# A change to a kernel

A Trainium2 kernel in Tile for eight cores. Each change is traced through the code before it is run; then its result is given, and at the end why.

## The inputs

From the reference program:

~~~python
kernel_name = 'mk_macaron_d1_jaxref_r8_3975e0'
_drawn_inputs = setup_float32
def setup_float32(seed: int=0):
    np.random.seed(seed)
    _w = jnp.asarray
    def _L0_attn_setup():
        import jax, jax.numpy as jnp
        import numpy as np
        HEADS = 16
        KV_HEADS = 4
        DIM_HEAD = 128
        DIM = 256
        ROPE_BASE = 10000.0
        def rotate_half(t):
            t1, t2 = jnp.split(t, 2, axis=-1)
            return jnp.concatenate((-t2, t1), axis=-1)
        def apply_rotary(t, cos, sin):
            return t * cos + rotate_half(t) * sin
        key = jax.random.key(0)
        ks = jax.random.split(key, 6)
        b, n = (4, 128)
        s = 1.0 / np.sqrt(DIM)
        x = jax.random.normal(ks[0], (b, n, DIM), dtype=jnp.float32)
        Wq = jax.random.normal(ks[1], (DIM, HEADS * DIM_HEAD), dtype=jnp.float32) * s
        Wk = jax.random.normal(ks[2], (DIM, KV_HEADS * DIM_HEAD), dtype=jnp.float32) * s
        Wv = jax.random.normal(ks[3], (DIM, KV_HEADS * DIM_HEAD), dtype=jnp.float32) * s
        Wo = jax.random.normal(ks[4], (HEADS * DIM_HEAD, DIM), dtype=jnp.float32) * s
        head_scale = 1.0 + 0.02 * jax.random.normal(ks[5], (1, HEADS, 1, 1), dtype=jnp.float32)
        return {'x': x, 'Wq': Wq, 'Wk': Wk, 'Wv': Wv, 'Wo': Wo, 'head_scale': head_scale}
    _L0_attn_in = _L0_attn_setup()
    def _L0_ffn_setup():
        import jax, jax.numpy as jnp
        import numpy as np
        D_MODEL = 256
        D_EXPERT = 1024
        EPS = 1e-08
        def ternary_quant(w):
            scale = jnp.mean(jnp.abs(w)) + EPS
            q = jnp.clip(jnp.round(w / scale), -1.0, 1.0) * scale
            return w + jax.lax.stop_gradient(q - w)
        key = jax.random.key(0)
        k_x, k_up, k_gate, k_down = jax.random.split(key, 4)
        std_in = 1.0 / np.sqrt(D_MODEL)
        std_exp = 1.0 / np.sqrt(D_EXPERT)
        return {'x': jax.random.normal(k_x, (4, 256, D_MODEL), dtype=jnp.float32), 'W_up': jax.random.normal(k_up, (D_EXPERT, D_MODEL), dtype=jnp.float32) * std_in, 'W_gate': jax.random.normal(k_gate, (D_EXPERT, D_MODEL), dtype=jnp.float32) * std_in, 'W_down': jax.random.normal(k_down, (D_MODEL, D_EXPERT), dtype=jnp.float32) * std_exp}
    _L0_ffn_in = _L0_ffn_setup()
    _d = {'L0_attn_x': _L0_attn_in['x'], 'L0_attn_Wq': _L0_attn_in['Wq'], 'L0_attn_Wk': _L0_attn_in['Wk'], 'L0_attn_Wv': _L0_attn_in['Wv'], 'L0_attn_Wo': _L0_attn_in['Wo'], 'L0_attn_head_scale': _L0_attn_in['head_scale'], 'L0_ffn_W_up': _L0_ffn_in['W_up'], 'L0_ffn_W_gate': _L0_ffn_in['W_gate'], 'L0_ffn_W_down': _L0_ffn_in['W_down']}
    _x0 = _d['L0_attn_x']
    _d['L0_attn_x'] = jax.random.normal(jax.random.fold_in(jax.random.key(0), 1), (16, 256, 256), dtype=_x0.dtype)
    del _x0
    return _d
def setup_float32(seed=0):
    import zlib
    import numpy as np
    out = dict(_drawn_inputs(seed))
    spreads = {}
    factors = {}
    for name, (base, spread) in spreads.items():
        noise = np.random.default_rng([zlib.crc32(name.encode()), seed]).standard_normal(out[name].shape)
        drawn = base * np.exp(spread * noise) if base else spread * noise
        out[name] = jnp.asarray(drawn.astype(out[name].dtype))
    for name, factor in factors.items():
        out[name] = (out[name] * factor).astype(out[name].dtype)
    return out
def setup_inputs():
    return {k: jnp.asarray(v).astype(jnp.bfloat16) for k, v in setup_float32(0).items()}
~~~

## The kernel

This version passes the check below.

~~~python
import contextlib
import numpy as np
import concourse.bass as bass
import concourse.tile as tile
from concourse import mybir
from concourse.libnrt import TRN2_NUM_CORES_PER_NODE as NODE
from concourse.libnrt import PhysicalAddress, get_dma_mask_from_physical, logical_to_physical_core_id
BF = mybir.dt.bfloat16
F32 = mybir.dt.float32
ALU = mybir.AluOpType
ACTF = mybir.ActivationFunctionType
AX = mybir.AxisListType
def input_shard_spec():
    return {"L0_attn_x": (("core_a", "core_b", "hbm"), None, None)}
def kernel(tc, ins, outs):
    nc = tc.nc
    x = ins["L0_attn_x"]
    out = outs[0]
    PE, ACT, DVE, POOL, SP = nc.tensor, nc.scalar, nc.vector, nc.gpsimd, nc.sync
    import ml_dtypes
    pos = np.arange(256, dtype=np.float32)
    inv = (1.0 / 10000.0 ** (np.arange(0, 128, 2, dtype=np.float32) / 128.0)).astype(np.float32)
    ang = pos[None, :] * np.concatenate([inv, inv])[:, None]
    cs_np = np.stack([np.cos(ang), np.sin(ang)], axis=1).astype(ml_dtypes.bfloat16)
    cs_d = nc.inline_tensor(np.ascontiguousarray(cs_np), name="rope_cs")
    with (
        tc.sbuf_pool(name="const", bufs=1) as cp,
        tc.sbuf_pool(name="work", bufs=3) as wp,
        tc.psum_pool(name="psum", bufs=8) as pp,
    ):
        def ps(shape=(128, 512), dt=F32):
            return pp.tile(list(shape), dt, tag="ps", name="ps")
        x_sb = cp.tile([128, 4, 256], BF, name="x_sb")
        wnat = [cp.tile([128, 1024], BF, name=f"wnat{h}") for h in range(2)]
        wraw_g = cp.tile([128, 2, 1024], BF, name="wraw_g")
        wraw_d = cp.tile([128, 8, 256], BF, name="wraw_d")
        wq = cp.tile([128, 2, 2048], BF, name="wq")
        wk = cp.tile([128, 2, 512], BF, name="wk")
        wkn = cp.tile([128, 2, 512], BF, name="wkn")
        wv = cp.tile([128, 2, 512], BF, name="wv")
        wo = cp.tile([128, 16, 256], BF, name="wo")
        hs = cp.tile([128, 16], BF, name="hs")
        cs = cp.tile([128, 2, 256], BF, name="cs")
        ident = cp.tile([128, 128], BF, name="ident_sb")
        xv = x.rearrange("b (t p) d -> p (b t) d", p=128)
        def load_up(eng, h):
            eng.dma_start(out=wnat[h][:].rearrange("p (t d) -> p t d", t=4),
                          in_=ins["L0_ffn_W_up"][h * 512:(h + 1) * 512].rearrange("(t p) d -> p t d", p=128))
        SP.dma_start(out=x_sb[:, 0:2], in_=xv[:, 0:2])
        load_up(SP, 0)
        load_up(ACT, 1)
        SP.dma_start(out=x_sb[:, 2:4], in_=xv[:, 2:4])
        SP.dma_start(out=wraw_g[:], in_=ins["L0_ffn_W_gate"][:, :], transpose=True)
        SP.dma_start(out=wraw_d[:], in_=ins["L0_ffn_W_down"][:, :], transpose=True)
        SP.dma_start(out=cs[:], in_=cs_d[:, :, :])
        SP.dma_start(out=wkn[:], in_=ins["L0_attn_Wk"].rearrange("(t p) d -> p t d", p=128))
        SP.dma_start(out=wv[:], in_=ins["L0_attn_Wv"].rearrange("(t p) d -> p t d", p=128))
        SP.dma_start(out=hs[:], in_=ins["L0_attn_head_scale"].rearrange("a h b c -> a (h b c)").broadcast_to([128, 16]))
        SP.dma_start(out=wo[:], in_=ins["L0_attn_Wo"].rearrange("(t p) d -> p t d", p=128))
        for p in range(2):
            for k in range(2):
                for v in range(2):
                    SP.dma_start(out=wq[:, k, p * 1024:(p + 1) * 1024].rearrange("q (th s f) -> q th s f", th=8, s=2)[:, :, v, :],
                                 in_=ins["L0_attn_Wq"][k * 128:(k + 1) * 128, p * 1024 + v * 512:p * 1024 + (v + 1) * 512].rearrange("q (th f) -> q th f", th=8))
        POOL.memset(ident[:], 0.0)
        POOL.affine_select(out=ident[:], in_=ident[:], pattern=[[-1, 128]], compare_op=ALU.not_equal,
                           fill=1.0, base=0, channel_multiplier=1)
        nhalf = cp.tile([128, 4], F32, name="nhalf")
        POOL.memset(nhalf[:], -0.5)
        ones = cp.tile([128, 128], F32, name="ones")
        DVE.memset(ones[:], 1.0 / 262144.0)
        epsc = cp.tile([128, 1], F32, name="epsc")
        DVE.memset(epsc[:], 1e-8 * 2048.0)
        magic = cp.tile([128, 1], F32, name="magic")
        DVE.memset(magic[:], 192.0)
        one_col = cp.tile([128, 2], BF, name="one_col")
        DVE.memset(one_col[:], 1.0)
        tiny = cp.tile([128, 2], BF, name="tiny")
        DVE.memset(tiny[:], 0.0)
        warm = cp.tile([128, 512], BF, name="warm")
        DVE.memset(warm[:], 0.0)
        vaug = cp.tile([128, 4, 2, 2, 130], BF, name="vaug")
        POOL.memset(vaug[:, :, :, :, 128:130], 1.0)
        every = cp.tile([128, 4, 8, 256], BF, name="every")
        mine = cp.tile([128, 4, 256], BF, name="mine")
        scal = cp.tile([128, 3, 2], F32, name="scal")
        wT = [cp.tile([128, 2, 1024], BF, name="wuT"), cp.tile([128, 2, 1024], BF, name="wgT"),
              cp.tile([128, 8, 256], BF, name="wdT")]
        wacc = [cp.tile([128, 4], F32, name=f"wacc{m}") for m in range(3)]
        wraw = {}
        def w_src(m, h):
            if m == 0:
                return wnat[h][:]
            if m == 1:
                return wraw_g[:, h, :]
            return wraw_d[:, 4 * h:4 * h + 4, :].rearrange("p a b -> p (a b)")
        def w_abs(m, h, col, eng, lo=0, hi=1024):
            w = w_src(m, h)[:, lo:hi]
            if eng is ACT:
                junk = wp.tile([128, 1024], BF, name="junk", tag="osb", bufs=3)
                ACT.activation(junk[:, lo:hi], w, ACTF.Abs, accum_out=wacc[m][:, col:col + 1])
            else:
                DVE.tensor_reduce(wacc[m][:, col:col + 1], w, AX.X, ALU.add, apply_absolute_value=True)
        def w_trans(h):
            pt = ps([128, 2, 512], BF)
            for e in range(4):
                for k in range(2):
                    PE.transpose(pt[:, k, e * 128:(e + 1) * 128], wnat[h][:, e * 256 + k * 128:e * 256 + k * 128 + 128], ident[:])
            wraw[h] = pt
        wmask = {}
        def w_mask(m, h):
            a = wmask[m, h] = wp.tile([128, 1024], BF, name="wmask", tag="pT0_1")
            DVE.tensor_scalar(a[:].bitcast(mybir.dt.uint16), w_src(m, h).bitcast(mybir.dt.uint16), 0x7FFF, None, ALU.bitwise_and)
        def w_sum(m, hs, col):
            tot = ps([128, 1])
            for h in hs:
                for c in range(8):
                    PE.matmul(tot[:], wmask[m, h][:, c * 128:(c + 1) * 128], one_col[:, 0:1],
                              start=h == hs[0] and c == 0, stop=h == hs[-1] and c == 7)
            DVE.tensor_copy(wacc[m][:, col:col + 1], tot[:])
        wtot = {}
        def w_tot(m):
            wtot[m] = ps([128, 1])
            PE.matmul(wtot[m][:], ones[:], epsc[:], start=True, stop=False)
        def w_add(m, cols, last=False):
            for c in cols:
                PE.matmul(wtot[m][:], ones[:], wacc[m][:, c:c + 1], start=False, stop=last and c == cols[-1])
        def w_fin(m):
            DVE.reciprocal(scal[:, m, 1:2], wtot[m][:])
            DVE.tensor_copy(scal[:, m, 0:1], wtot[m][:])
        wz = {}
        def up_round(h, eng, lo=0, hi=512):
            z = wz[0, h, lo] = wp.tile([128, 2, 512], BF, name="zu", tag="oT", bufs=8)
            if eng is ACT:
                ACT.activation(z[:, :, 0:hi - lo], wraw[h][:, :, lo:hi], ACTF.Identity, bias=magic[:], scale=scal[:, 0, 1:2])
            else:
                DVE.tensor_scalar(z[:, :, 0:hi - lo], wraw[h][:, :, lo:hi], scal[:, 0, 1:2], 192.0, ALU.mult, ALU.add)
        def up_clip(h):
            for lo in (0, 256):
                z = wz[0, h, lo][:, :, 0:256]
                DVE.tensor_scalar(z, z, 192.0, 1.0, ALU.subtract, ALU.min)
            for lo in (0, 256):
                DVE.tensor_scalar(wT[0][:, :, h * 512 + lo:h * 512 + lo + 256], wz[0, h, lo][:, :, 0:256], -1.0, None, ALU.max)
        def w_round(m, h, eng):
            z = wz[m, h] = wp.tile([128, 1024], BF, name="z", tag="pT0_0")
            if eng is ACT:
                ACT.activation(z[:], w_src(m, h), ACTF.Identity, bias=magic[:], scale=scal[:, m, 1:2])
            else:
                eng.tensor_scalar(z[:], w_src(m, h), scal[:, m, 1:2], 192.0, ALU.mult, ALU.add)
        def w_clip(m, h):
            z = wz[m, h]
            DVE.tensor_scalar(z[:], z[:], 192.0, 1.0, ALU.subtract, ALU.min)
            dst = wT[1][:, h, :] if m == 1 else wT[2][:, 4 * h:4 * h + 4, :].rearrange("p a b -> p (a b)")
            DVE.tensor_scalar(dst, z[:], -1.0, None, ALU.max)
        cfin = cp.tile([128, 1], F32, name="cfin")
        pow_inst = []
        def ln_s(src, t, st=None):
            if st is None:
                st = wp.tile([128, 2, 6], F32, name="st")
            else:
                st = st[0]
            DVE.bn_stats(st[:, t, :], src[:, t, :])
            if t == 0:
                mv = wp.tile([128, 2, 2], F32, name="mv")
                DVE.bn_aggr(mv[:, 0, :], st[:, 0, :])
                st = (st, mv)
            return st
        def ln_a(src, st=None):
            if st is None:
                st = ln_s(src, 0)
                ln_s(src, 1, st)
            st, mv = st
            DVE.bn_aggr(mv[:, 1, :], st[:, 1, :])
            ve = wp.tile([128, 2], F32, name="ve")
            DVE.tensor_scalar(ve[:], mv[:, :, 1], 1e-5, None, ALU.add)
            rs = wp.tile([128, 2], F32, name="rs")
            pow_inst.append(POOL.tensor_tensor(rs[:], ve[:], nhalf[:, 0:2], ALU.pow))
            return (src, mv, rs)
        def ln_b(s, xn=None):
            src, mv, rs = s
            if xn is None:
                xn = wp.tile([128, 2, 256], BF, name="xn")
            for t in range(2):
                DVE.tensor_scalar(xn[:, t, :], src[:, t, :], mv[:, t, 0:1], rs[:, t:t + 1], ALU.subtract, ALU.mult)
            return xn
        def ln_c(xn, xT=None, eng=None):
            pt = ps([128, 2, 2, 128], BF)
            for t in range(2):
                for k in range(2):
                    PE.transpose(pt[:, k, t, :], xn[:, t, k * 128:(k + 1) * 128], ident[:])
            if xT is None:
                xT = wp.tile([128, 2, 256], BF, name="xT")
            if eng is DVE:
                DVE.tensor_copy(xT[:], pt[:].rearrange("p k t c -> p k (t c)"))
            else:
                ACT.copy(xT[:], pt[:].rearrange("p k t c -> p k (t c)"))
            return xT
        def ffn_up(xT, g, sl):
            pu = ps()
            for e in range(2):
                et = g * 2 + e
                for k in range(2):
                    PE.matmul(pu[:, e * 256:(e + 1) * 256], wT[0][:, k, et * 128:(et + 1) * 128], xT[:, k, :], start=k == 0, stop=k == 1)
            ACT.activation(sl[:, g, :], pu[:], ACTF.Silu, scale=scal[:, 0, 0:1])
        def ffn_gate(xT, g, sl, hT, via_act=False):
            pg = ps()
            for e in range(2):
                et = g * 2 + e
                for k in range(2):
                    PE.matmul(pg[:, e * 256:(e + 1) * 256], wT[1][:, k, et * 128:(et + 1) * 128], xT[:, k, :], start=k == 0, stop=k == 1)
            src = pg
            if via_act:
                src = wp.tile([128, 512], BF, name="gt", bufs=2)
                ACT.copy(src[:], pg[:])
            DVE.tensor_tensor(hT[g][:].rearrange("p a b -> p (a b)"), src[:], sl[:, g, :], ALU.mult)
        def ffn_down(hT, res, dst, ts=(0, 1), gs=(0, 1, 2, 3)):
            es = [g * 2 + e for g in gs for e in range(2)]
            for t in ts:
                pd = ps([128, 256])
                for n, e in enumerate(es):
                    PE.matmul(pd[:], hT[e // 2][:, e % 2, t * 128:(t + 1) * 128], wT[2][:, e, :], start=n == 0, stop=n == 7)
                DVE.scalar_tensor_tensor(dst[:, t, :], pd[:], cfin[:], res[:, t, :], ALU.mult, ALU.add)
        def new_sl():
            return wp.tile([128, 4, 512], BF, name="sl", bufs=2), [wp.tile([128, 2, 256], BF, name=f"hT{g}", bufs=2) for g in range(4)]
        x1a = cp.tile([128, 2, 2, 256], F32, name="x1a")
        x2a = cp.tile([128, 2, 2, 256], F32, name="x2a")
        x1 = [x1a[:, b] for b in range(2)]
        x2 = [x2a[:, b] for b in range(2)]
        xs = [x_sb[:, 2 * b:2 * b + 2, :] for b in range(2)]
        guard_engines = [mybir.EngineType.SP, mybir.EngineType.PE, mybir.EngineType.Activation, mybir.EngineType.DVE, mybir.EngineType.Pool]
        RLO, RHI = 1e-25, 1e25
        stack = contextlib.ExitStack()
        def scale_wo(*qs):
            for q in qs:
                POOL.tensor_tensor(wo[:, q:q + 2, :], wo[:, q:q + 2, :],
                                   hs[:, q:q + 2].unsqueeze(2).broadcast_to([128, 2, 256]), ALU.mult)
        ms_region = tc.manual_schedule(engines={mybir.EngineType.PE, mybir.EngineType.Activation,
                                                mybir.EngineType.DVE, mybir.EngineType.Pool})
        ms_region.__enter__()
        sl0, hT0 = new_sl()
        sl1, hT1 = new_sl()
        ACT.activation(tiny[:], tiny[:], ACTF.Silu)
        def warm_up(n):
            pwarm = ps()
            for _ in range(n):
                PE.matmul(pwarm[:], warm[:, 0:128], warm[:], start=True, stop=True)
        warm_up(6)
        st0 = ln_s(xs[0], 0)
        ln_s(xs[0], 1, st0)
        l0 = ln_a(xs[0], st0)
        w_abs(0, 1, 2, ACT)
        w_abs(0, 0, 0, DVE, 0, 512)
        w_abs(0, 0, 1, ACT, 512, 1024)
        w_trans(1)
        w_tot(0)
        w_add(0, (2, 1, 0), True)
        xn0 = ln_b(l0)
        st1 = ln_s(xs[1], 0)
        xT0 = ln_c(xn0)
        ln_s(xs[1], 1, st1)
        w_fin(0)
        w_trans(0)
        warm_up(3)
        up_round(1, DVE, 0, 256)
        up_round(1, DVE, 256, 512)
        up_round(0, ACT, 0, 256)
        up_round(0, ACT, 256, 512)
        up_clip(1)
        w_abs(1, 0, 0, ACT)
        l1 = ln_a(xs[1], st1)
        up_clip(0)
        ffn_up(xT0, 2, sl0)
        ffn_up(xT0, 3, sl0)
        w_mask(1, 1)
        xn1 = ln_b(l1)
        w_mask(2, 0)
        w_mask(2, 1)
        ffn_up(xT0, 0, sl0)
        w_tot(1)
        w_add(1, (0,))
        w_sum(1, (1,), 1)
        xT1 = ln_c(xn1, eng=DVE)
        ffn_up(xT0, 1, sl0)
        w_add(1, (1,), True)
        w_tot(2)
        w_sum(2, (0, 1), 0)
        w_fin(1)
        w_round(1, 0, DVE)
        w_round(1, 1, POOL)
        w_clip(1, 0)
        ffn_up(xT1, 0, sl1)
        w_add(2, (0,), True)
        w_fin(2)
        w_round(2, 0, DVE)
        w_round(2, 1, POOL)
        ffn_up(xT1, 1, sl1)
        w_clip(1, 1)
        ffn_up(xT1, 2, sl1)
        ffn_up(xT1, 3, sl1)
        DVE.tensor_scalar(cfin[:], scal[:, 1, 0:1], scal[:, 2, 0:1], 0.5, ALU.mult, ALU.mult)
        w_clip(2, 0)
        w_clip(2, 1)
        ffn_gate(xT0, 2, sl0, hT0, True)
        ffn_gate(xT0, 3, sl0, hT0, True)
        ffn_gate(xT0, 0, sl0, hT0, True)
        ffn_gate(xT0, 1, sl0, hT0, True)
        ffn_gate(xT1, 0, sl1, hT1, True)
        for k in range(2):
            for p in range(2):
                for v in range(2):
                    POOL.tensor_copy(wk[:, k, p * 256:(p + 1) * 256].rearrange("q (h s f) -> q h s f", h=2, s=2)[:, :, v, :],
                                     wkn[:, k, p * 256 + v * 128:p * 256 + v * 128 + 128].rearrange("q (h f) -> q h f", h=2))
        scale_wo(0, 2, 4, 6)
        xT = [None, None]
        ffn_down(hT0, xs[0], x1[0], (0,), (2, 3, 0, 1))
        st0 = ln_s(x1[0], 0)
        ffn_down(hT0, xs[0], x1[0], (1,), (2, 3, 0, 1))
        ln_s(x1[0], 1, st0)
        l0 = ln_a(x1[0], st0)
        ffn_gate(xT1, 1, sl1, hT1, True)
        ffn_gate(xT1, 2, sl1, hT1, True)
        ffn_gate(xT1, 3, sl1, hT1, True)
        scale_wo(8, 10, 12, 14)
        xn0 = ln_b(l0)
        ffn_down(hT1, xs[1], x1[1], (0,))
        st1 = ln_s(x1[1], 0)
        xT[0] = ln_c(xn0)
        ffn_down(hT1, xs[1], x1[1], (1,))
        ln_s(x1[1], 1, st1)
        l1 = ln_a(x1[1], st1)
        ms_region.__exit__(None, None, None)
        SC = 1.0 / float(np.sqrt(np.float32(128.0)))
        cosb = cs[:, 0, :].unsqueeze(1).broadcast_to([128, 4, 256])
        sinb = cs[:, 1, :].unsqueeze(1).broadcast_to([128, 4, 256])
        pT0, pT1 = {}, {}
        last_mask, last_exp = [], []
        kr = cp.tile([128, 4, 2, 256], BF, name="kr")
        qr = cp.tile([128, 4, 2, 4, 256], BF, name="qr")
        ri_all = cp.tile([128, 64], F32, name="ri_all")
        osb = {}
        oT = {}
        def k_proj(b):
            ks = wp.tile([128, 2, 2, 256], BF, name="ks", bufs=2)
            for p in range(2):
                pk = ps()
                for half in range(2):
                    for k in range(2):
                        PE.matmul(pk[:, half * 256:(half + 1) * 256], wk[:, k, (2 * p + half) * 128:(2 * p + half + 1) * 128],
                                  xT[b][:, k, :], start=k == 0, stop=k == 1)
                ACT.copy(ks[:, :, p, :], pk[:].rearrange("p (a i) -> p a i", a=2))
            return ks
        def k_rope(b, ks):
            f = lambda a: a.rearrange("p a n i -> p (a n) i")
            mc = wp.tile([128, 2, 2, 256], BF, name="kmc", bufs=2)
            ms = wp.tile([128, 2, 2, 256], BF, name="kms", bufs=2)
            DVE.tensor_tensor(f(mc[:]), f(ks[:]), cosb, ALU.mult)
            DVE.tensor_tensor(f(ms[:]), f(ks[:]), sinb, ALU.mult)
            DVE.tensor_tensor(kr[:, 2 * b:2 * b + 2, 0, :], mc[:, 0], ms[:, 1], ALU.subtract)
            DVE.tensor_tensor(kr[:, 2 * b:2 * b + 2, 1, :], mc[:, 1], ms[:, 0], ALU.add)
        def v_proj(b):
            for jt in range(2):
                pv = ps()
                for k in range(2):
                    PE.matmul(pv[:], xT[b][:, k, jt * 128:(jt + 1) * 128], wv[:, k, :], start=k == 0, stop=k == 1)
                ACT.copy(vaug[:, 2 * b:2 * b + 2, jt, :, 0:128], pv[:].rearrange("p (a v d) -> p a v d", a=2, v=2))
        def q_proj(b, p):
            qs = wp.tile([128, 2, 2, 2, 256], BF, name="qs", bufs=2)
            for g in range(2):
                for half in range(2):
                    pq = ps()
                    for t2 in range(2):
                        t = g * 2 + t2
                        for k in range(2):
                            qc = p * 1024 + (t * 2 + half) * 128
                            PE.matmul(pq[:, t2 * 256:(t2 + 1) * 256], wq[:, k, qc:qc + 128], xT[b][:, k, :], start=k == 0, stop=k == 1)
                    ACT.copy(qs[:, g, half].rearrange("p n i -> p (n i)"), pq[:])
            return qs
        def q_rope(b, p, qs):
            f = lambda a: a.rearrange("p a n i -> p (a n) i")
            qd = qr[:, 2 * b + p]
            mcs, mss = [], []
            for g in range(2):
                mcs.append(wp.tile([128, 2, 2, 256], BF, name=f"qmc{g}", bufs=2))
                mss.append(wp.tile([128, 2, 2, 256], BF, name=f"qms{g}", bufs=2))
            POOL.tensor_tensor(f(mss[1][:]), f(qs[:, 1]), sinb, ALU.mult)
            DVE.tensor_tensor(f(mcs[0][:]), f(qs[:, 0]), cosb, ALU.mult)
            DVE.tensor_tensor(f(mss[0][:]), f(qs[:, 0]), sinb, ALU.mult)
            DVE.tensor_tensor(qd[:, 0, 0:2], mcs[0][:, 0], mss[0][:, 1], ALU.subtract)
            DVE.tensor_tensor(qd[:, 1, 0:2], mcs[0][:, 1], mss[0][:, 0], ALU.add)
            DVE.tensor_tensor(f(mcs[1][:]), f(qs[:, 1]), cosb, ALU.mult)
            DVE.tensor_tensor(qd[:, 0, 2:4], mcs[1][:, 0], mss[1][:, 1], ALU.subtract)
            DVE.tensor_tensor(qd[:, 1, 2:4], mcs[1][:, 1], mss[1][:, 0], ALU.add)
        def scores(b, p):
            for s in range(2):
                pT0[b, p, s] = wp.tile([128, 4, 256], BF, name=f"pT0_{s}", tag=f"pT0_{s}")
                pT1[b, p, s] = wp.tile([128, 4, 128], BF, name=f"pT1_{s}")
            for piece in range(3):
                sc = [ps(), ps()]
                for half in range(2):
                    for s in range(2):
                        r = slice(64 * s, 64 * s + 64)
                        if piece < 2:
                            PE.matmul(sc[s][:].rearrange("p (n i) -> p n i", n=2), kr[r, 2 * b + p, half, 0:128],
                                      qr[r, 2 * b + p, half, 2 * piece:2 * piece + 2, :], start=half == 0, stop=half == 1)
                        else:
                            PE.matmul(sc[s][:].rearrange("p (n i) -> p n i", n=4), kr[r, 2 * b + p, half, 128:256],
                                      qr[r, 2 * b + p, half, :, 128:256], start=half == 0, stop=half == 1)
                for s in range(2):
                    if piece < 2:
                        n = 2
                        dst = pT0[b, p, s][:, 2 * piece:2 * piece + 2, :]
                        m = pT0[b, p, s][:, 2 * piece:2 * piece + 2, 0:128]
                    else:
                        n = 4
                        dst = m = pT1[b, p, s][:]
                    last_exp.append(ACT.activation(dst, sc[s][:].rearrange("p (n i) -> p n i", n=n), ACTF.Exp, scale=SC))
                    last_mask.append(POOL.affine_select(out=m, in_=m, pattern=[[0, n], [1, 128]], compare_op=ALU.is_ge,
                                                        fill=0.0, base=0, channel_multiplier=-1))
        def av(b, p, ss=(0, 1)):
            for s in ss:
                kv = 2 * p + s
                o = osb[b, kv] = wp.tile([128, 8, 128], BF, name="osb", tag="osb", bufs=3)
                for u0, n in ((0, 3), (3, 3), (6, 2)):
                    po = ps([128, 3, 129])
                    for j in range(n):
                        u = u0 + j
                        it, t = u // 4, u % 4
                        PE.matmul(po[:, j, :], pT0[b, p, s][:, t, it * 128:(it + 1) * 128], vaug[:, 2 * b + p, 0, s, 0:129], start=True, stop=it == 0)
                        if it == 1:
                            PE.matmul(po[:, j, :], pT1[b, p, s][:, t, :], vaug[:, 2 * b + p, 1, s, 0:129], start=False, stop=True)
                    ri = ri_all[:, (b * 4 + kv) * 8 + u0:(b * 4 + kv) * 8 + u0 + n]
                    DVE.reciprocal(ri, po[:, 0:n, 128])
                    if u0 == 6:
                        for j in range(n):
                            ACT.activation(o[:, u0 + j, :], po[:, j, 0:128], ACTF.Copy, scale=ri[:, j:j + 1])
                    else:
                        DVE.tensor_tensor(o[:, u0:u0 + n, :], po[:, 0:n, 0:128],
                                          ri.unsqueeze(2).broadcast_to([128, n, 128]), ALU.mult)
        def o_trans_dma(b, p):
            for s in range(2):
                kv = 2 * p + s
                oT[b, kv] = wp.tile([128, 8, 128], BF, name="oT", bufs=8)
                SP.dma_start(out=oT[b, kv][:], in_=osb[b, kv][:].rearrange("p u d -> p (u d)"), transpose=True)
        def o_trans(b, p, ss=(0, 1)):
            for s in ss:
                kv = 2 * p + s
                pt = ps([128, 8, 128], BF)
                for u in range(8):
                    PE.transpose(pt[:, u, :], osb[b, kv][:, u, :], ident[:])
                oT[b, kv] = wp.tile([128, 8, 128], BF, name="oT", bufs=8)
                ACT.copy(oT[b, kv][:], pt[:])
        def w_out(b, its=(0, 1)):
            for it in its:
                pw = ps([128, 256])
                for h in range(16):
                    PE.matmul(pw[:], oT[b, h // 4][:, it * 4 + h % 4, :], wo[:, h, :], start=h == 0, stop=h == 15)
                DVE.tensor_tensor(x2[b][:, it, :], x1[b][:, it, :], pw[:], ALU.add)
        def guard_a():
            m2 = cp.tile([128, 4], F32, name="m2")
            DVE.tensor_reduce(m2[:, 0:1], ri_all[:], AX.X, ALU.max)
            DVE.tensor_reduce(m2[:, 1:2], ri_all[:], AX.X, ALU.min)
            DVE.tensor_scalar(m2[:, 2:3], m2[:, 1:2], RLO, None, ALU.is_lt)
            DVE.scalar_tensor_tensor(m2[:, 3:4], m2[:, 0:1], RHI, m2[:, 2:3], ALU.is_gt, ALU.add)
            return m2
        def guard_b(m2):
            cnt = ps([1, 1])
            PE.matmul(cnt[:], m2[:, 3:4], ones[:, 0:1], start=True, stop=True)
            flag = cp.tile([1, 1], mybir.dt.int32, name="flag")
            DVE.tensor_scalar(flag[:], cnt[:], 0.0, None, ALU.is_gt)
            return flag
        def exact_attention():
            with tc.For_i(0, 2) as b:
                for it in range(2):
                    DVE.tensor_copy(x2a[:, bass.ds(b, 1), it, :], x1a[:, bass.ds(b, 1), it, :])
                with tc.For_i(0, 2) as p, tc.For_i(0, 4) as t:
                    bp = b * 2 + p
                    qe = wp.tile([128, 2, 256], BF, name="qe", bufs=1)
                    ke = wp.tile([128, 2, 256], BF, name="ke", bufs=1)
                    for half in range(2):
                        DVE.tensor_copy(qe[:, half, :], qr[:, bass.ds(bp, 1), half, bass.ds(t, 1), :])
                        DVE.tensor_copy(ke[:, half, :], kr[:, bass.ds(bp, 1), half, :])
                    for s in range(2):
                        r = slice(64 * s, 64 * s + 64)
                        for it in range(2):
                            w = (it + 1) * 128
                            sc = ps([128, 256])
                            for half in range(2):
                                PE.matmul(sc[:, 0:w], qe[r, half, it * 128:(it + 1) * 128],
                                          ke[r, half, 0:w], start=half == 0, stop=half == 1)
                            sf = wp.tile([128, 256], F32, name="sf", bufs=1)
                            DVE.tensor_scalar(sf[:, 0:w], sc[:, 0:w], SC, None, ALU.mult)
                            POOL.affine_select(out=sf[:, w - 128:w], in_=sf[:, w - 128:w], pattern=[[-1, 128]], compare_op=ALU.is_ge,
                                               fill=-3.4e38, base=0, channel_multiplier=1)
                            mx = wp.tile([128, 4], F32, name="mx", bufs=2)
                            DVE.tensor_reduce(mx[:, 0:1], sf[:, 0:w], AX.X, ALU.max)
                            DVE.tensor_scalar(mx[:, 1:2], mx[:, 0:1], -1.0, None, ALU.mult)
                            pe = wp.tile([128, 256], BF, name="pe", bufs=1)
                            ACT.activation(pe[:, 0:w], sf[:, 0:w], ACTF.Exp, bias=mx[:, 1:2], accum_out=mx[:, 2:3])
                            DVE.reciprocal(mx[:, 3:4], mx[:, 2:3])
                            DVE.tensor_scalar(pe[:, 0:w], pe[:, 0:w], mx[:, 3:4], None, ALU.mult)
                            pt = ps([128, 2, 128], BF)
                            for jt in range(it + 1):
                                PE.transpose(pt[:, jt, :], pe[:, jt * 128:(jt + 1) * 128], ident[:])
                            pq = wp.tile([128, 2, 128], BF, name="pq", bufs=1)
                            DVE.tensor_copy(pq[:, 0:it + 1], pt[:, 0:it + 1])
                            po = ps([128, 128])
                            for jt in range(it + 1):
                                PE.matmul(po[:], vaug[:, bass.ds(bp, 1), jt, s, 0:128], pq[:, jt, :], start=jt == 0, stop=jt == it)
                            ob = wp.tile([128, 128], BF, name="ob", bufs=1)
                            ACT.copy(ob[:], po[:])
                            pw = ps([128, 256])
                            PE.matmul(pw[:], ob[:], wo[:, bass.ds(p * 8 + t + 4 * s, 1), :], start=True, stop=True)
                            DVE.tensor_tensor(x2a[:, bass.ds(b, 1), it, :], x2a[:, bass.ds(b, 1), it, :], pw[:], ALU.add)
        ks0 = k_proj(0)
        xn1 = ln_b(l1)
        v_proj(0)
        k_rope(0, ks0)
        q00 = q_proj(0, 0)
        xT[1] = ln_c(xn1)
        q_rope(0, 0, q00)
        q01 = q_proj(0, 1)
        ks1 = k_proj(1)
        q_rope(0, 1, q01)
        v_proj(1)
        q10 = q_proj(1, 0)
        scores(0, 0)
        k_rope(1, ks1)
        scores(0, 1)
        q_rope(1, 0, q10)
        av(0, 0)
        q11 = q_proj(1, 1)
        o_trans_dma(0, 0)
        scores(1, 0)
        q_rope(1, 1, q11)
        av(0, 1)
        o_trans_dma(0, 1)
        scores(1, 1)
        av(1, 0)
        ms_region = tc.manual_schedule(engines={mybir.EngineType.PE, mybir.EngineType.DVE, mybir.EngineType.Activation,
                                                mybir.EngineType.Pool})
        ms_region.__enter__()
        with tc.issue_after(last_exp[-1].ins):
            ACT.activation(tiny[:], tiny[:], ACTF.Silu)
        o_trans_dma(1, 0)
        av(1, 1, (0,))
        w_out(0, (0,))
        st0 = ln_s(x2[0], 0)
        av(1, 1, (1,))
        w_out(0, (1,))
        ln_s(x2[0], 1, st0)
        l0 = ln_a(x2[0], st0)
        o_trans(1, 1)
        xn0 = ln_b(l0)
        m2 = guard_a()
        w_out(1, (0,))
        st1 = ln_s(x2[1], 0)
        xT0 = ln_c(xn0)
        w_out(1, (1,))
        ln_s(x2[1], 1, st1)
        l1 = ln_a(x2[1], st1)
        flag = guard_b(m2)
        cc = stack.enter_context(tc.collective(replica_groups=[list(range(8))], shared_outs=[every[:]], sems=4))
        sl0, hT0 = new_sl()
        def up_gate0(g, xT0):
            ffn_up(xT0, g, sl0)
            ffn_gate(xT0, g, sl0, hT0)
        for g in range(2):
            up_gate0(g, xT0)
        unsafe = nc.values_load(flag[:], engines=guard_engines)
        xn1 = ln_b(l1)
        for g in range(2, 4):
            up_gate0(g, xT0)
        ffn_down(hT0, x2[0], mine[:, 0:2, :], (0,))
        xT1 = ln_c(xn1)
        ffn_down(hT0, x2[0], mine[:, 0:2, :], (1,))
        with tc.If(unsafe, preferred_fallthrough_block=True):
            exact_attention()
            ln_c(ln_b(ln_a(x2[0])), xT0)
            for g in range(4):
                up_gate0(g, xT0)
            ffn_down(hT0, x2[0], mine[:, 0:2, :])
            ln_c(ln_b(ln_a(x2[1])), xT1)
        ms_region.__exit__(None, None, None)
        sl1, hT1 = new_sl()
        for g in range(4):
            ffn_up(xT1, g, sl1)
            ffn_gate(xT1, g, sl1, hT1)
        ffn_down(hT1, x2[1], mine[:, 2:4, :])
        plan = {}
        for par in range(2):
            phys = [logical_to_physical_core_id(lg, par, trn_type="TRN2") for lg in range(NODE)]
            for lg in range(NODE):
                plan[par, phys[lg]] = (lg % 8, phys[lg - lg % 8])
        def popcount(m):
            return bin(m).count("1")
        ov = out.rearrange("(r b) (t p) d -> b t p r d", r=8, t=2)
        for i in range(4):
            ACT.dma_start(out=ov[i // 2, i % 2][:, 0, :], in_=mine[:, i, :])
        if True:
            for arm in tc.SwitchCoreId([mybir.EngineType.Pool, mybir.EngineType.SP], n=2 * NODE):
                par = arm.node_id_4 & 1
                rank, root = plan[par, arm.pa.phys]
                if rank != 0:
                    pa = PhysicalAddress.from_phys(root)
                    mask = get_dma_mask_from_physical(arm.pa.phys, root)
                    for i in range(4):
                        cc.remote_dma(every[:, i, rank, :], mine[:, i, :], remote_sem=cc.sems[i],
                                      pid=pa.pnc, routing_id=pa.rid, dma_engine_mask=mask)
                else:
                    cc.wait_entry_barrier(synchronizes=[])
                    first = [k for k, v in plan.items() if k[0] == par and v[1] == arm.pa.phys and v[0] != 0]
                    inc = sum(popcount(get_dma_mask_from_physical(ph, root)) for _, ph in first)
                    for i in range(4):
                        cc.wait_inc(cc.sems[i], inc, acquire=[every[:, i]])
                        SP.dma_start(out=ov[i // 2, i % 2][:, 1:8, :], in_=every[:, i, 1:8, :])
        stack.close()
~~~

## The check

Each version is built for the chip and then run in the instruction-level simulator with its race detector on. The run must end, and the outputs must be finite and agree with the reference within bounds. A version can fail by a data race, a semaphore race, a deadlock, NaN or inf, wrong values, a read of memory that it has not written, or a refusal by the build. The simulator fills memory that was never written with NaN and refuses most reads of bytes that still belong to an earlier tile. Tile gives a tile its slot at its first write; tiles of one tag take their slots in the order in which the code first writes them, while other ready work may be reordered; a deadlock over slots is found when the kernel is built.

## Change 1, to the kernel above

~~~diff
--- before.py
+++ after.py
@@ -213,13 +213,18 @@
                 src = wp.tile([128, 512], BF, name="gt", bufs=2)
                 ACT.copy(src[:], pg[:])
             DVE.tensor_tensor(hT[g][:].rearrange("p a b -> p (a b)"), src[:], sl[:, g, :], ALU.mult)
+        def down_mm(hT, t, gs=(0, 1, 2, 3), pd=None):
+            if pd is None:
+                pd = ps([128, 256])
+            es = [g * 2 + e for g in gs for e in range(2)]
+            for n, e in enumerate(es):
+                PE.matmul(pd[:], hT[e // 2][:, e % 2, t * 128:(t + 1) * 128], wT[2][:, e, :], start=n == 0, stop=n == 7)
+            return pd
+        def down_add(pd, res, dst):
+            DVE.scalar_tensor_tensor(dst, pd[:], cfin[:], res, ALU.mult, ALU.add)
         def ffn_down(hT, res, dst, ts=(0, 1), gs=(0, 1, 2, 3)):
-            es = [g * 2 + e for g in gs for e in range(2)]
             for t in ts:
-                pd = ps([128, 256])
-                for n, e in enumerate(es):
-                    PE.matmul(pd[:], hT[e // 2][:, e % 2, t * 128:(t + 1) * 128], wT[2][:, e, :], start=n == 0, stop=n == 7)
-                DVE.scalar_tensor_tensor(dst[:, t, :], pd[:], cfin[:], res[:, t, :], ALU.mult, ALU.add)
+                down_add(down_mm(hT, t, gs), res[:, t, :], dst[:, t, :])
         def new_sl():
             return wp.tile([128, 4, 512], BF, name="sl", bufs=2), [wp.tile([128, 2, 256], BF, name=f"hT{g}", bufs=2) for g in range(4)]
         x1a = cp.tile([128, 2, 2, 256], F32, name="x1a")
@@ -282,11 +287,11 @@
         xT1 = ln_c(xn1, eng=DVE)
         ffn_up(xT0, 1, sl0)
         w_add(1, (1,), True)
-        w_tot(2)
-        w_sum(2, (0, 1), 0)
         w_fin(1)
         w_round(1, 0, DVE)
         w_round(1, 1, POOL)
+        w_tot(2)
+        w_sum(2, (0, 1), 0)
         w_clip(1, 0)
         ffn_up(xT1, 0, sl1)
         w_add(2, (0,), True)
@@ -572,20 +577,40 @@
             up_gate0(g, xT0)
         ffn_down(hT0, x2[0], mine[:, 0:2, :], (0,))
         xT1 = ln_c(xn1)
-        ffn_down(hT0, x2[0], mine[:, 0:2, :], (1,))
+        pd1 = down_mm(hT0, 1)
         with tc.If(unsafe, preferred_fallthrough_block=True):
             exact_attention()
             ln_c(ln_b(ln_a(x2[0])), xT0)
             for g in range(4):
                 up_gate0(g, xT0)
-            ffn_down(hT0, x2[0], mine[:, 0:2, :])
+            ffn_down(hT0, x2[0], mine[:, 0:2, :], (0,))
             ln_c(ln_b(ln_a(x2[1])), xT1)
+            down_mm(hT0, 1, pd=pd1)
+        down_add(pd1, x2[0][:, 1, :], mine[:, 1, :])
+        def ffn_tile(t):
+            tok = slice(t * 128, (t + 1) * 128)
+            hs_ = []
+            for g in range(2):
+                pu, pg = ps(), ps()
+                sl = wp.tile([128, 512], BF, name="slt", tag="gt", bufs=2)
+                for w, pd in ((0, pu), (1, pg)):
+                    for e in range(4):
+                        et = g * 4 + e
+                        for k in range(2):
+                            PE.matmul(pd[:, e * 128:(e + 1) * 128], wT[w][:, k, et * 128:(et + 1) * 128], xT1[:, k, tok], start=k == 0, stop=k == 1)
+                    if w == 0:
+                        ACT.activation(sl[:], pu[:], ACTF.Silu, scale=scal[:, 0, 0:1])
+                for half in range(2):
+                    h = wp.tile([128, 256], BF, name="ht", tag=f"hT{g * 2 + half}", bufs=2)
+                    hs_.append(h)
+                    DVE.tensor_tensor(h[:], pg[:, half * 256:(half + 1) * 256], sl[:, half * 256:(half + 1) * 256], ALU.mult)
+            pd = ps([128, 256])
+            for e in range(8):
+                PE.matmul(pd[:], hs_[e // 2][:, (e % 2) * 128:(e % 2) * 128 + 128], wT[2][:, e, :], start=e == 0, stop=e == 7)
+            DVE.scalar_tensor_tensor(mine[:, 2 + t, :], pd[:], cfin[:], x2[1][:, t, :], ALU.mult, ALU.add)
+        ffn_tile(0)
+        ffn_tile(1)
         ms_region.__exit__(None, None, None)
-        sl1, hT1 = new_sl()
-        for g in range(4):
-            ffn_up(xT1, g, sl1)
-            ffn_gate(xT1, g, sl1, hT1)
-        ffn_down(hT1, x2[1], mine[:, 2:4, :])
         plan = {}
         for par in range(2):
             phys = [logical_to_physical_core_id(lg, par, trn_type="TRN2") for lg in range(NODE)]
~~~

### Trace

1. The diff, hunk by hunk.
 - `ffn_down` is split into `down_mm` (PSUM tag `ps`, reads `hT`, `wT[2]`) and `down_add` (DVE; reads `pd`, `cfin`, `res`).
 - `w_tot(2)` and `w_sum(2, (0, 1), 0)` move below `w_fin(1)` and the two `w_round(1, ...)`; tags `ps`, `pT0_0`, `pT0_1`, buffer `wacc[2]`.
 - Row tile 1 of batch 0: the matmuls fill `pd1` before the `tc.If`, are repeated inside it into the same `pd1`, and the add comes after it.
 - `ffn_tile(t)` replaces the last up/gate/down pass; tags `ps`, `gt`, `hT0`..`hT3`, buffers `xT1`, `mine[:, 2 + t]`. It runs before `ms_region.__exit__`.

2. Refactor. For `gs=(2, 3, 0, 1)`, `es` is 4,5,6,7,0,1,2,3: eight entries, so `n` runs 0 to 7 and `stop=n == 7` falls on the last. `down_add(down_mm(hT, t, gs), res[:, t, :], dst[:, t, :])` emits the same eight matmuls and the same DVE instruction per `t`. The operands `res[:, t, :]` and `dst[:, t, :]` are [128,256], as is `pd[:]`. This is equivalent.

3. Reordered quantisation, PE side. PE order was `w_add(1, (1,), True)`, `w_tot(2)`, `w_sum(2)`, `ffn_up(xT1, 0, sl1)`. `w_fin` and `w_round` put nothing on PE, so PE's order is unchanged.
 DVE order becomes reciprocal and copy for m=1, round (1,0), copy of `tot` into `wacc[2]`, clip (1,0). Could DVE wait on something behind it? The copy needs the 16 matmuls of `w_sum(2)`, which need `wmask[2, 0]` and `wmask[2, 1]`, both made earlier on DVE by `w_mask`. `w_fin(1)` needs `w_add(1, (1,), True)`, which needs `wacc[1]` column 1, copied by `w_sum(1, (1,), 1)` earlier. No cycle.
 The later `w_add(2, (0,), True)` reads `wacc[2][:, 0:1]`, still written first by that copy.

4. Slots for hunk 2. Tag `pT0_0` has three buffers: z(1,0), z(1,1), z(2,0), z(2,1) in that order, as before. The fourth needs z(1,0) released after `w_clip(1, 0)`, which stands before `w_round(2, 0, DVE)` in DVE order; POOL only waits. Tag `pT0_1` holds three masks, each last read by `w_sum`, well before the scores. PSUM: `wtot[1]` is alive until `w_fin(1)`, with `wtot[2]`, a `tot` and one or two `pu` tiles, fewer than eight. The step closes.

5. `pd1`, ordinary path. `pd1 = down_mm(hT0, 1)` writes all 256 columns of a bank with `start` on the first matmul. `hT0` was filled by `up_gate0` for g 0 to 3 earlier. With the branch not taken, `down_add(pd1, x2[0][:, 1, :], mine[:, 1, :])` reads finished sums. `x2[0]` tile 1 was written by `w_out(0, (1,))`. The result equals the old one.

6. `pd1`, fallback path. `exact_attention()` rewrites `x2a`; `ln_c(..., xT0)` and `up_gate0` rewrite `xT0`, `sl0`, `hT0`. `down_mm(hT0, 1, pd=pd1)` then starts a fresh group in the same bank. The Trainium skill's PSUM page says that a `first_mm` matmul clears the bits and overwrites, so the stale sum is dropped. The add after the If reads the rewritten `x2[0]`. `mine[:, 0]` is redone inside by `ffn_down(..., (0,))`. `xT1` is rebuilt too, before `ffn_tile`. Values hold on both paths.

7. Can `pd1`, alive across the whole If, starve tag `ps`? One body trip of `exact_attention` uses `sc`, `pt`, `po`, `pw` in turn, four trips per loop body, 16 tiles. Each is read soon after being written and then releasable. If slots were tied to a fixed rotation, the eighth new tile would land on `pd1`'s bank and wait for a release that comes after the If. Slots are instead taken from a free pool, so seven banks remain and a trip needs about four. No wait points forward. The other tiles in the If (`pu`, `pg`, `pd`, and `pt` of `ln_c`) also drain at once.

8. `ffn_tile` indices. For g=0, e=0: `et` 0, columns 0:128 of `pu`; g=0, e=3: `et` 3, columns 384:512; g=1, e=3: `et` 7, so 7*128+128=1024, the end of `wT[w][:, k]`. `w` 0 selects up, 1 selects gate. `xT1[:, k, tok]` for t=1 is 128:256; `ln_c` lays `xT1` out as `(t c)`, so that is row tile 1.
 `hs_` gets g*2+half: entry 0 holds et 0,1; entry 3 holds et 6,7. The down loop at e=5 reads `hs_[2]` columns 128:256, which is et 5, with `wT[2][:, 5, :]`. The destination is `mine[:, 2 + t, :]`, rows 2 and 3, formerly `mine[:, 2:4, :]`. Correct.

9. Several `start` matmuls in one bank: `pu` takes four groups in columns 0, 128, 256, 384. Does the start of e=1 destroy e=0? The group e=0 closed at k=1 before e=1 begins, and the clear removes bits, not data, as the PSUM page states. Only an open group would lose its sum. None is open.

10. Operand legality. DVE multiply: `pg` in PSUM, `sl` in SBUF, one PSUM input. The final `scalar_tensor_tensor` has `pd` in PSUM and `x2[1]` in SBUF. The activation reads PSUM and writes bf16 to SBUF. The pd of 256 fp32 columns is 1 KiB and `pu` is exactly 2 KiB. All are within a bank.

11. Slots of `gt` and `hT`. `slt` is [128,512] BF like `gt`, bufs 2; the seven earlier users ended with the first feed-forward. Four new tiles: the third (t=1, g=0) needs both DVE multiplies of t=0, g=0, which precede in DVE order and depend on earlier PE and ACT work.
 `ht` is 512 bytes in slots of 1024, smaller than the tag's maximum. Per tag: the first-layer `hT0` and `hT1` tiles are done; the second `hT0` tile holds one slot until the If's last matmul; `ht` of t=0 takes the other; `ht` of t=1 takes whichever frees first. All those reads lie before it in PE order. No cycle, and SBUF does not grow.

12. PE, ACT and DVE order after the If: DVE runs `down_add` first, freeing `pd1`; PE runs pu, pg, pu, pg, pd per tile, five banks. With PE running ahead to t=1, allocation waits only on ACT and DVE readers that already have their inputs. The silu waits for `pu`, which PE issues before `pg`.

13. Later readers. `ACT.dma_start(... mine[:, i, :])` and `cc.remote_dma(... mine[:, i, :])` read rows 0 to 3; row 1 is now written after the If, rows 2 and 3 by `ffn_tile`, all before them in code, so dependencies are tracked. Semaphore counts `inc` are untouched. The manual region now has instructions after the If; the printed lines already put an If inside that region, and nothing printed shows a restriction there.

14. Weighing. No fault was found. The riskiest access is the read of `pd1` across the If; it closes on `down_mm(hT0, 1, pd=pd1)` inside the branch and `pd1 = down_mm(hT0, 1)` before it, with seven free banks for the branch. The residual doubt is how the build treats the held tile and the code after the If. The forecast is a pass.

Verdict before the run: it passes the check (chance of passing: 85 in 100).

### Result

The version deadlocked.

~~~text
concourse.bass_interp.DeadlockException: Deadlock detected!
Tile ps_1360 (needed by I-1316, BassTileLoopBlock from kernel.py::477) is waiting for a slot of tag 'ps' (without tag= or offset=, a tile's tag is its name) of pool 'psum' (bufs=8); only 1 of that tag's slots is held (by ps_1306), but this control-flow block can't start until as many are free as its body uses.
If the tiles on a line above must be live at the same time, raise bufs= for their tag or give some of them another tag.
Core 0 deadlocked waiting for tile slot ps_1360 (space=PSUM, bytes=262144, tag=Some("ps_psum_101")) in instruction I-1316
Core 0, ins I-1469, InstBNStats from kernel.py::162 deadlocked waiting for instruction I-1328, InstTensorCopy from kernel.py::479 to complete in instruction I-1469
Core 0, ins I-1469, InstBNStats from kernel.py::162 deadlocked waiting for instruction I-1439, InstTensorTensor from kernel.py::518 to complete in instruction I-1469
Core 0, ins I-1469, InstBNStats from kernel.py::162 deadlocked waiting for instruction I-1316, BassTileLoopBlock from kernel.py::477 to start in instruction I-1469
Core 0, ins I-1471, InstBNStatsAggregate from kernel.py::165 deadlocked waiting for instruction I-1469, InstBNStats from kernel.py::162 to complete in instruction I-1471
Core 0, ins I-1472, InstBNStats from kernel.py::162 deadlocked waiting for instruction I-1328, InstTensorCopy from kernel.py::479 to complete in instruction I-1472
Core 0, ins I-1472, InstBNStats from kernel.py::162 deadlocked waiting for instruction I-1439, InstTensorTensor from kernel.py::518 to complete in instruction I-1472
Core 0, ins I-1472, InstBNStats from kernel.py::162 deadlocked waiting for instruction I-1471, InstBNStatsAggregate from kernel.py::165 to start in instru
~~~

## Trying a fix

The message says that loop block I-1316 cannot start because ps_1306 holds one of the eight `ps` slots. The block needs as many free slots as its body uses. `exact_attention` writes `sc`, `pt`, `po` and `pw` for each of four `s`, `it` pairs: 16 tiles, so likely all eight slots. Step 7 counted only simultaneous use. ps_1306 is likely `pd1`, filled before the If, written again in it and read by `down_add` after it: its release waits for the If, and the loop for its release. The BNStats I-1469 and I-1472 are followers; the last line is cut. The deferred add is the fault. With its body as written, the loop block needs all eight banks free when it starts, and no ninth exists for another tag, so here `pd1` is consumed before the If and the branch completes row tile 1 itself.

~~~diff
--- before.py
+++ after.py
@@ -578,5 +578,5 @@
         ffn_down(hT0, x2[0], mine[:, 0:2, :], (0,))
         xT1 = ln_c(xn1)
-        pd1 = down_mm(hT0, 1)
+        down_add(down_mm(hT0, 1), x2[0][:, 1, :], mine[:, 1, :])
         with tc.If(unsafe, preferred_fallthrough_block=True):
             exact_attention()
@@ -584,8 +584,6 @@
             for g in range(4):
                 up_gate0(g, xT0)
-            ffn_down(hT0, x2[0], mine[:, 0:2, :], (0,))
+            ffn_down(hT0, x2[0], mine[:, 0:2, :])
             ln_c(ln_b(ln_a(x2[1])), xT1)
-            down_mm(hT0, 1, pd=pd1)
-        down_add(pd1, x2[0][:, 1, :], mine[:, 1, :])
         def ffn_tile(t):
             tok = slice(t * 128, (t + 1) * 128)
~~~

No `ps` tile now lives across the If: the last one before it is read by a DVE add standing ahead of the branch, so all eight slots can be free when the loop starts. Both paths write `mine[:, 0:2]` completely. No space is added. The remaining risk is `ffn_tile`, placed after the If in the manual region, with its `gt` and `hT` slots, which the first fault may have hidden. Its waits point backward, so a pass is likely. Chance of passing: 88 in 100.

The patched version passed the check.

The run confirms that with no `ps` tile held across the If the loop block gets its slots, and that `ffn_tile` and the moved `w_tot(2)` lines pass beside it; it does not test the hunks singly, and the patched version was not run on a chip. The patch cures the fault. It gives up the deferred add of row tile 1, which the fallback now repeats, and leaves `pd=None` in `down_mm` unused.

## Why change 1 failed

A control-flow block is admitted whole, by the message's rule that it "can't start until as many are free as its body uses". The loop body here creates at least as many `ps` tiles as the tag has slots and so needs them all, however briefly each is live. Before the change, `ffn_down(hT0, x2[0], mine[:, 0:2, :], (1,))` ended with its DVE add ahead of the `tc.If`, so the branch found every `ps` slot free. Change 1 put that add behind the `tc.If`: `pd1` kept one slot, the loop block inside the branch could not start with seven, and the add that would have released the slot stood behind the branch.

On a chip. The build stops while the instructions are being ordered, so no program exists and nothing reaches a chip.

The trace in hindsight. Step 7 asked the right question and closed it wrongly: "seven banks remain and a trip needs about four. No wait points forward." It had just counted 16 tiles per trip, then replaced that count by the tiles live at one moment. It assumed that, because slots inside a loop are taken one at a time as tiles drain, the loop block can start with fewer slots free than its body uses. Setting the `ps()` calls of one trip beside a tile whose last reader follows the branch shows the forward wait before any run.

Step 14 repeats the mistake as "seven free banks for the branch". Step 11 says seven earlier users of `gt`; `ffn_gate` is called with `True` eight times, which changes nothing there.

Steps 5 and 6 on the values of `pd1` are consistent with the code; the build stopped in the first version, and the patched version has no `pd1`.

To carry over. When a change keeps a pooled tile live across an `If` or loop, count all tiles of that tag which the block's body creates, not those live at one moment, and check that the slots left free still cover them before the block starts. A body that creates more tiles than the tag has slots and does not itself use the held tile, like the loop here, needs every slot free: the kernel before the change passes with 16 against eight, and the failing version waits with seven free.
